# A change to a kernel

A Trainium2 kernel in raw Bass. Each change is traced through the code before it is run; then its result is given, and at the end why.

## The inputs

From the reference program:

~~~python
kernel_name = 'mk_macaron_d1_jaxref_r8_c54fbb'
_drawn_inputs = setup_inputs
def setup_inputs(seed: int=0):
    np.random.seed(seed)
    _w = jnp.asarray
    def _L0_attn_setup():
        import jax, jax.numpy as jnp
        import numpy as np
        key = jax.random.key(seed)
        ks = jax.random.split(key, 5)
        B, T, D = (4, 512, 128)
        x = jax.random.normal(ks[0], (B, T, D), dtype=jnp.float32)
        Wqkv = jax.random.normal(ks[1], (D, 3 * D), dtype=jnp.float32) * D ** (-0.5)
        bqkv = jax.random.normal(ks[2], (3 * D,), dtype=jnp.float32) * 0.02
        Wout = jax.random.normal(ks[3], (D, D), dtype=jnp.float32) * D ** (-0.5)
        bout = jax.random.normal(ks[4], (D,), dtype=jnp.float32) * 0.02
        return {'x': x, 'Wqkv': Wqkv, 'bqkv': bqkv, 'Wout': Wout, 'bout': bout}
    _L0_attn_in = _L0_attn_setup()
    def _L0_ffn_setup():
        import jax, jax.numpy as jnp
        import numpy as np
        N_EMBD = 128
        NUM_EXPERTS = 8
        TOP_K = 2
        D_FF = 4 * N_EMBD
        B, S = (4, 256)
        key = jax.random.key(seed)
        ks = jax.random.split(key, 7)
        scale = lambda fan_in: 1.0 / np.sqrt(fan_in)
        x = jax.random.normal(ks[0], (B, S, N_EMBD), dtype=jnp.float32)
        W_router = jax.random.normal(ks[1], (N_EMBD, NUM_EXPERTS), dtype=jnp.float32) * scale(N_EMBD)
        b_router = jnp.zeros((NUM_EXPERTS,), dtype=jnp.float32)
        W1 = jax.random.normal(ks[2], (NUM_EXPERTS, N_EMBD, D_FF), dtype=jnp.float32) * scale(N_EMBD)
        b1 = jnp.zeros((NUM_EXPERTS, D_FF), dtype=jnp.float32)
        W2 = jax.random.normal(ks[3], (NUM_EXPERTS, D_FF, N_EMBD), dtype=jnp.float32) * scale(D_FF)
        b2 = jnpp = jnp.zeros((NUM_EXPERTS, N_EMBD), dtype=jnp.float32)
        return {'x': x, 'W_router': W_router, 'b_router': b_router, 'W1': W1, 'b1': b1, 'W2': W2, 'b2': b2}
    _L0_ffn_in = _L0_ffn_setup()
    _d = {'L0_attn_x': _L0_attn_in['x'], 'L0_attn_Wqkv': _L0_attn_in['Wqkv'], 'L0_attn_bqkv': _L0_attn_in['bqkv'], 'L0_attn_Wout': _L0_attn_in['Wout'], 'L0_attn_bout': _L0_attn_in['bout'], 'L0_ffn_W_router': _L0_ffn_in['W_router'], 'L0_ffn_b_router': _L0_ffn_in['b_router'], 'L0_ffn_W1': _L0_ffn_in['W1'], 'L0_ffn_b1': _L0_ffn_in['b1'], 'L0_ffn_W2': _L0_ffn_in['W2'], 'L0_ffn_b2': _L0_ffn_in['b2']}
    _x0 = _d['L0_attn_x']
    _d['L0_attn_x'] = jax.random.normal(jax.random.fold_in(jax.random.key(seed), 1), (4, 512, 128), dtype=_x0.dtype)
    del _x0
    return _d
def setup_inputs(seed=0):
    import zlib
    import numpy as np
    out = dict(_drawn_inputs(seed))
    spreads = {'L0_ffn_b_router': (0.0, 0.1), 'L0_ffn_b1': (0.0, 0.1), 'L0_ffn_b2': (0.0, 0.1)}
    factors = {'L0_attn_bqkv': 2.812}
    for name, (base, spread) in spreads.items():
        noise = np.random.default_rng([zlib.crc32(name.encode()), seed]).standard_normal(out[name].shape)
        drawn = base * np.exp(spread * noise) if base else spread * noise
        out[name] = jnp.asarray(drawn.astype(out[name].dtype))
    for name, factor in factors.items():
        out[name] = (out[name] * factor).astype(out[name].dtype)
    return out
~~~

## The kernel

This version passes the check below. Parts that the changes do not touch are left out, as marked.

~~~python
from contextlib import ExitStack
import concourse.bass as bass
from concourse import mybir
P = 128
F32 = mybir.dt.float32
F16 = mybir.dt.float16
I32 = mybir.dt.int32
ALU = mybir.AluOpType
ACT = mybir.ActivationFunctionType
AX_X = mybir.AxisListType.X
EPS = 1e-5
W_SCALE = 64.0
FAR = -3.0e38
def macaron(nc, x, w_qkv, b_qkv, w_out, b_out, w_router, b_router, w1, b1, w2, b2, out):
    BATCH, SEQ, D = x.shape
# ... lines 16 to 29 stand in the diff
    tok_rows = [nc.dram_tensor(f"tok_rows{k}", (BLOCK, 2 * D), F16, kind="Internal").ap() for k in range(NB)]
    slot_rows = [nc.dram_tensor(f"slot_rows{k}", (SLOT_TILES * P, D), F32, kind="Internal").ap() for k in range(NB)]
    with ExitStack() as ctx:
        def sb(name, shape, dt=F32):
            return ctx.enter_context(nc.sbuf_tensor(name, shape, dt))
        def sem(name):
            return ctx.enter_context(nc.semaphore(name))
        bank = [ctx.enter_context(nc.psum_tensor(f"bank{i}", [P, 512], F32)) for i in range(8)]
        def bank16(i):
            return bank[i][:, :].bitcast(F16)
        res = sb("res", [P, BATCH * TB, D])
        ident = sb("ident", [P, P])
        ident16 = sb("ident16", [P, P], F16)
        before16 = sb("before16", [P, P], F16)
        ones16 = sb("ones16", [P, P], F16)
# ... lines 45 to 50 stand in the diff
        w1_raw = sb("w1_raw", [P, E, FF])
        w2_raw = sb("w2_raw", [P, E, CH, D])
        w1_s = sb("w1_s", [P, E, 2, FF], F16)
        w2_s = sb("w2_s", [P, E, CH, 2, D], F16)
        wr = sb("wr", [P, E])
# ... lines 56 to 60 left out
        b_o = sb("b_o", [P, D])
# ... lines 62 to 69 left out
        xn = sb("xn", [P, NT, D])
        x_s = sb("x_s", [P, NB, NT, 2, D], F16)
        xnT = sb("xnT", [P, NT * P])
# ... lines 73 to 93 left out
        sp_f = sb("sp_f", [P, 2, NT * 2])
        t3 = sb("t3", [P, SLOT_TILES, E])
        eid_f = sb("eid_f", [P, SLOT_TILES])
        eid = sb("eid", [P, NB, SLOT_TILES], I32)
        tile_oh = sb("tile_oh", [P, NT * 2, SLOT_TILES], F16)
        tile_id = sb("tile_id", [P, NT * 2, SLOT_TILES], F16)
        pos_oh = sb("pos_oh", [P, NT * 2, P], F16)
        ids = sb("ids", [P, NB, SLOT_TILES], I32)
        got = sb("got", [P, NG, 2 * D], F16)
        xT = sb("xT", [P, 2, 2 * D], F16)
        hid = sb("hid", [P, 2, FF])
        h_s = sb("h_s", [P, 2, 2, FF], F16)
        y_lo = sb("y_lo", [P, 2, D])
# ... lines 107 to 113 stand in the diff
        kv = sb("kv", [P, TB, 2 * D])
        k_sq = sb("k_sq", [P, TB, D])
        k_ss = sb("k_ss", [P, TB])
        r_k = sb("r_k", [P, TB])
        r_q = sb("r_q", [P, TB])
# ... lines 119 to 125 stand in the diff
        w1_in = [sem(f"w1_in{e}") for e in range(E)]
        w2_in = [sem(f"w2_in{e}") for e in range(E)]
        consts = sem("consts")
# ... lines 129 to 135 left out
        r_xn = sem("r_xn")
        r_hi = sem("r_hi")
        r_lo = sem("r_lo")
        r_store = [sem(f"r_store{k}") for k in range(NB)]
        r_T = sem("r_T")
        r_xT = sem("r_xT")
        r_lg = sem("r_lg")
# ... lines 143 to 148 left out
        r_oh = sem("r_oh")
        r_ids = sem("r_ids")
        r_idc = sem("r_idc")
        r_eid = sem("r_eid")
        f_got = [sem(f"f_got{i}") for i in range(NG)]
        f_T = sem("f_T")
        f_xT = sem("f_xT")
        f_m1 = sem("f_m1")
        f_hid = sem("f_hid")
        f_hs = sem("f_hs")
        f_m2 = sem("f_m2")
        f_y = sem("f_y")
        f_st = [sem(f"f_st{i}") for i in range(NY)]
        c_got = [sem(f"c_got{t}") for t in range(NT)]
        c_done = sem("c_done")
        a_n = sem("a_n")
        a_T = sem("a_T")
# ... lines 166 to 170 left out
        a_p = sem("a_p")
        a_ss = sem("a_ss")
        a_sum = sem("a_sum")
# ... lines 174 to 179 stand in the diff
        a_kk = sem("a_kk")
        out_st = sem("out_st")
        def stored_all(eng, n):
# ... lines 183 to 188 stand in the diff
            for b in range(BATCH):
                sp.dma_start(res[:, b * TB:(b + 1) * TB, :], x_v[b]).then_inc(x_in[b], 16)
                if b == 0:
                    sp.dma_start(wr[:, :], w_router).then_inc(small_in, 16)
                    sp.dma_start(b_r[:, :], b_router.rearrange("(a n) -> a n", a=1).to_broadcast((P, E))).then_inc(small_in, 16)
            for e in range(E):
                sp.dma_start(w1_raw[:, e, :], w1[e]).then_inc(w1_in[e], 16)
            def store_tokens(n):
                k = n % NB
                for b in range(BB):
                    sp.wait_ge(r_lo, n * BB + b + 1)
                    sp.dma_start(tok_rows[k].rearrange("(b p j) d -> b p (j d)", b=BB, j=TB)[b],
                                 x_s[:, k, b * TB:(b + 1) * TB, :, :].rearrange("p t h d -> p (t h d)")).then_inc(r_store[k], 16)
            def store_slots(n):
                k = n % NB
                for j in range(SLOT_TILES):
                    q = n * SLOT_TILES + j
                    sp.wait_ge(f_y, q + 1)
                    sp.dma_start(slot_rows[k][j * P:(j + 1) * P, :], y_sb[:, q % NY, :]).then_inc(f_st[q % NY], 16)
# ... lines 208 to 212 left out
            for b in range(BATCH):
                sp.wait_ge(c_done, (LAYERS - 1) * BATCH + b + 1)
                sp.dma_start(out_v[b], res[:, b * TB:(b + 1) * TB, :]).then_inc(out_st, 16)
            sp.wait_ge(out_st, 16 * BATCH)
        @block.gpsimd
        def _(pool):
            g = nc.gpsimd
            g.memset(ident[:, :], 0.0).then_inc(consts, 1)
            g.memset(ones16[:, :], 1.0).then_inc(consts, 1)
            g.memset(ones[:, :], 1.0).then_inc(consts, 1)
            g.memset(t2[:, :, :], 1.0).then_inc(consts, 1)
            pool.wait_ge(consts, 4)
            g.affine_select(out=ident[:, :], in_=ident[:, :], compare_op=ALU.not_equal, fill=1.0, base=0,
                            pattern=[[-1, P]], channel_multiplier=1).then_inc(consts, 1)
            pool.wait_ge(consts, 5)
            g.tensor_copy(ident16[:, :], ident[:, :]).then_inc(consts, 1)
            g.affine_select(out=before16[:, :], in_=ones16[:, :], compare_op=ALU.is_gt, fill=0.0, base=0,
                            pattern=[[1, P]], channel_multiplier=-1).then_inc(consts, 1)
            g.affine_select(out=before_e[:, :, :], in_=t2[:, :, :], compare_op=ALU.is_gt, fill=0.0, base=0,
                            pattern=[[1, E], [-1, E]], channel_multiplier=0).then_inc(consts, 1)
            g.iota(iota_pos[:, :], [[1, P]], base=0, channel_multiplier=0,
                   allow_small_or_imprecise_dtypes=True).then_inc(consts, 1)
            g.iota(iota_tile[:, :], [[1, SLOT_TILES]], base=0, channel_multiplier=0,
                   allow_small_or_imprecise_dtypes=True).then_inc(consts, 1)
            g.iota(prio[:, :], [[-1, E]], base=E, channel_multiplier=0,
# ... lines 238 to 243 stand in the diff
            for e in range(E):
                pool.wait_ge(w2_scaled, e + 1)
                pool.wait_ge(w2_hi, e + 1)
                g.tensor_tensor(w2_s[:, e, :, 1, :], w2_raw[:, e, :, :], w2_s[:, e, :, 0, :], ALU.subtract).then_inc(w2_lo, 1)
            def dispatch(n, j):
                k, q = n % NB, n * SLOT_TILES + j
                if j == 0:
                    pool.wait_ge(r_idc, n + 1)
                    pool.wait_ge(r_store[k], 16 * BB * (n // NB + 1))
                if q >= NG:
                    pool.wait_ge(f_T, q - NG + 1)
                g.indirect_dma_start(got[:, q % NG, :], None, tok_rows[k],
                                     bass.IndirectOffsetOnAxis(ap=ids[:, k, j:j + 1], axis=0)).then_inc(f_got[q % NG], 16)
            def bring_back(n, i):
                k, t, c = n % NB, i // 2, i % 2
                if i == 0:
                    stored_all(pool, n)
                if c == 0 and n:
# ... lines 262 to 291 stand in the diff
                act.wait_ge(w2_scaled, e + 1)
                s.activation(w2_s[:, e, :, 0, :], w2_raw[:, e, :, :], ACT.Copy).then_inc(w2_hi, 1)
            roots = [0]
            def root_act(cols):
# ... lines 296 to 316 stand in the diff
            def tokens_T(q):
                act.wait_ge(f_T, q + 1)
                if q >= 2:
                    act.wait_ge(f_m1, q - 1)
                s.activation(xT[:, q % 2, :], bank16(4 + q % 2)[:, 0:2 * D], ACT.Copy).then_inc(f_xT, 1)
            def hidden(q, e):
                act.wait_ge(f_m1, q + 1)
                if q >= 2:
                    act.wait_ge(f_hs, q - 1)
                for c in range(CH):
                    r = s.activation(hid[:, q % 2, c * P:(c + 1) * P], bank[q % 2][:, c * P:(c + 1) * P], ACT.Relu,
                                     bias=bias_cols[:, bass.ds(e * CH + c, 1)], scale=1.0 / W_SCALE)
                r.then_inc(f_hid, 1)
            def experts(n):
                act.wait_ge(r_eid, n + 1)
                tokens_T(n * SLOT_TILES)
                for j in range(SLOT_TILES):
# ... lines 334 to 347 stand in the diff
                bq = bias_cols[:, E * CH:E * CH + 1]
                s.activation(q32[:, :], bank[0][:, :], ACT.Identity, bias=bq).then_inc(a_qe, 1)
                s.activation(q_sq[:, :], bank[0][:, :], ACT.Square, bias=bq).then_inc(a_qe, 1)
                act.wait_ge(a_kv, 2 * b + 2)
                if b:
                    act.wait_ge(a_kk, TB * b)
                for t in range(TB):
# ... lines 355 to 380 stand in the diff
            count = [0]
            def link(ins):
                count[0] += 1
                ins.then_inc(chain, 1)
                dve.wait_ge(chain, count[0])
# ... lines 386 to 394 left out
            def moments(src, tiles):
                cols = slice(tiles[0], tiles[-1] + 1)
                for t in tiles:
                    r = v.bn_stats(stats[:, t, :], src(t))
                link(r)
                for t in tiles:
                    r = v.bn_aggr(mv[:, t, :], stats[:, t, :])
                link(r)
                v.tensor_scalar(sq[:, cols], mv[:, cols, 1], EPS, None, ALU.add).then_inc(root_of, 1)
            def normalise(src, tiles, dst, done):
                cols = slice(tiles[0], tiles[-1] + 1)
                link(inverse_root(rstd[:, cols], cols))
# ... lines 407 to 430 stand in the diff
                dve.wait_ge(r_lg, (n + 1) * BB)
                link(v.tensor_tensor(lg[:, :, :], bank[4][:, 0:NT * E].rearrange("p (t e) -> p t e", e=E),
                                     b_r[:, :].unsqueeze(1).to_broadcast((P, NT, E)), ALU.add))
                for c in range(2):
                    link(v.tensor_reduce(top[:, c, :], lg[:, :, :], AX_X, ALU.max))
                    link(v.tensor_tensor(t0[:, :, :], lg[:, :, :], top[:, c, :].unsqueeze(2).to_broadcast((P, NT, E)), ALU.is_equal))
                    link(v.tensor_tensor(t1[:, :, :], t0[:, :, :], pri, ALU.mult))
                    link(v.tensor_reduce(pr[:, :], t1[:, :, :], AX_X, ALU.max))
                    link(v.tensor_tensor(oh[:, c, :, :], pri, pr[:, :].unsqueeze(2).to_broadcast((P, NT, E)), ALU.is_equal))
                    if c == 0:
                        link(v.scalar_tensor_tensor(out=lg[:, :, :], in0=oh[:, 0, :, :], scalar=FAR, in1=lg[:, :, :],
                                                    op0=ALU.mult, op1=ALU.add))
                v.tensor_tensor(mask16[:, :, :], oh[:, 0, :, :], oh[:, 1, :, :], ALU.add).then_inc(r_mask, 1)
                v.tensor_tensor(dlt[:, :], top[:, 1, :], top[:, 0, :], ALU.subtract).then_inc(r_dlt, 1)
            def weights(n):
                k = n % NB
                dve.wait_ge(r_ex, n + 1)
                link(v.tensor_scalar(den[:, :], ex[:, k, :], 1.0, None, ALU.add))
                link(v.reciprocal(den[:, :], den[:, :]))
                v.tensor_scalar(wgt[:, k, 0, :], den[:, :], 0.5, None, ALU.mult)
                link(v.scalar_tensor_tensor(out=wgt[:, k, 1, :], in0=den[:, :], scalar=0.5, in1=ex[:, k, :],
                                            op0=ALU.mult, op1=ALU.mult))
            def place(n):
# ... lines 454 to 466 left out
                link(v.tensor_copy(slot_i[:, k, :, :], slot[:, :, :]))
                flat = slot_i[:, k, :, :].rearrange("p t c -> p (t c)")
                v.tensor_scalar(sp_i[:, 0, :], flat, 7, None, ALU.arith_shift_right)
                link(v.tensor_scalar(sp_i[:, 1, :], flat, P - 1, None, ALU.bitwise_and))
                link(v.tensor_copy(sp_f[:, :, :], sp_i[:, :, :]))
# ... lines 472 to 479 stand in the diff
                                tok_id[:, :, :].rearrange("p t c -> p (t c)").unsqueeze(2).to_broadcast((P, I, SLOT_TILES)),
                                ALU.mult).then_inc(r_oh, 1)
                link(v.tensor_tensor(t3[:, :, :], iota_tile[:, :].unsqueeze(2).to_broadcast((P, SLOT_TILES, E)),
                                     start[:, :].unsqueeze(1).to_broadcast((P, SLOT_TILES, E)), ALU.is_ge))
                link(v.tensor_reduce(eid_f[:, :], t3[:, :, :], AX_X, ALU.add))
                v.tensor_scalar(eid[:, k, :], eid_f[:, :], -1.0, None, ALU.add).then_inc(r_eid, 1)
                dve.wait_ge(r_ids, n + 1)
                v.tensor_copy(ids[:, k, :], bank[5][:, 256:256 + SLOT_TILES]).then_inc(r_idc, 1)
            def split_hidden(q):
                dve.wait_ge(f_hid, q + 1)
# ... lines 490 to 492 left out
                v.tensor_tensor(h_s[:, q % 2, 1, :], hid[:, q % 2, :], h_s[:, q % 2, 0, :], ALU.subtract).then_inc(f_hs, 1)
            def expert_out(q, e):
                dve.wait_ge(f_m2, q + 1)
                if q >= 2:
                    dve.wait_ge(f_y, q - 1)
                ps = bank[2 + q % 2]
                link(v.scalar_tensor_tensor(out=y_lo[:, q % 2, :], in0=ps[:, D:2 * D], scalar=1.0 / W_SCALE,
                                            in1=b_2[:, bass.ds(e, 1), :].rearrange("p a d -> p (a d)"),
                                            op0=ALU.mult, op1=ALU.add))
                if q >= NY:
                    dve.wait_ge(f_st[q % NY], 16 * (q // NY))
                v.scalar_tensor_tensor(out=y_sb[:, q % NY, :], in0=ps[:, 0:D], scalar=1.0 / W_SCALE, in1=y_lo[:, q % 2, :],
                                       op0=ALU.mult, op1=ALU.add).then_inc(f_y, 1)
            def experts(n):
                split_hidden(n * SLOT_TILES)
                for j in range(SLOT_TILES):
# ... lines 509 to 516 stand in the diff
                    dve.wait_ge(c_got[t], 32 * (n + 1))
                    v.scalar_tensor_tensor(out=part[:, t, :], in0=back[:, t, 0, :], scalar=wgt[:, k, 0, t:t + 1],
                                           in1=res[:, k * NT + t, :], op0=ALU.mult, op1=ALU.add).then_inc(chain, 1)
                    count[0] += 1
                dve.wait_ge(chain, count[0])
                for t in range(b * TB, (b + 1) * TB):
# ... lines 523 to 536 stand in the diff
                                    b_kv[:, :].unsqueeze(1).to_broadcast((P, 2, 2 * D)), ALU.add).then_inc(a_kv, 1)
                dve.wait_ge(a_kv, 2 * b + 2)
                if b:
# ... lines 540 to 543 left out
                inverse_root(r_k[:, :], cols).then_inc(a_p, 1)
                dve.wait_ge(a_p, b + 1)
                dve.wait_ge(a_ss, b + 1)
                v.tensor_copy(sq[:, cols], bank[3][:, 0:TB]).then_inc(root_of, 1)
                link(inverse_root(r_q[:, :], cols))
                dve.wait_ge(a_sum, b + 1)
                link(v.tensor_copy(kv_sum[:, :], bank[4][:, 0:1]))
# ... lines 551 to 610 stand in the diff
                mm(bank[5][:, 0:NT * E], before16[:, :], m, start=True, stop=False, skip_group_check=True)
                for s in range(1, NT):
                    mm(bank[5][:, s * E:NT * E], ones16[:, :], m[:, 0:(NT - s) * E], start=False, stop=(s == NT - 1), skip_group_check=True)
                for t in range(NT):
                    r = mm(bank[4][:, 256:256 + E], ones16[:, :], m[:, t * E:(t + 1) * E], start=(t == 0), stop=(t == NT - 1))
                r.then_inc(r_pre, 1)
                pe.wait_ge(r_oh, 2 * (n + 1))
                for i in range(2 * NT):
                    r = mm(bank[5][:, 256:256 + SLOT_TILES], pos_oh[:, i, :], tile_id[:, i, :], start=(i == 0), stop=(i == 2 * NT - 1))
# ... lines 620 to 634 stand in the diff
                    w = [w1_s[:, bass.ds(e, 1), h, c * P:(c + 1) * P].rearrange("p a f -> p (a f)") for h in range(2)]
                    mm(o, w[0], x_hi, start=True, stop=False)
                    mm(o, w[0], x_lo, start=False, stop=False)
                    r = mm(o, w[1], x_hi, start=False, stop=True)
# ... lines 639 to 646 stand in the diff
                    mm(o[:, 0:2 * D], h_s[:, q % 2, 0, c * P:(c + 1) * P], w, start=(c == 0), stop=False, skip_group_check=True)
                    r = mm(o[:, 0:D], h_s[:, q % 2, 1, c * P:(c + 1) * P], w[:, 0:D], start=False, stop=(c == CH - 1), skip_group_check=True)
                r.then_inc(f_m2, 1)
# ... lines 650 to 675 stand in the diff
                    pe.wait_ge(a_kv, 2 * b)
                mm(bank[0][:, :], wqkv[:, 0:D], a_xT[:, :], start=True, stop=True).then_inc(a_q, 1)
                for t in range(TB):
                    r = mm(bank[1 + t // 2][:, (t % 2) * 2 * D:(t % 2 + 1) * 2 * D], a_xT[:, t * P:(t + 1) * P], wqkv[:, D:3 * D],
# ... lines 680 to 682 left out
                if b:
                    pe.wait_ge(a_res, b)
                for t in range(TB):
                    r = mm(bank[3][:, t:t + 1], q_sq[:, t * P:(t + 1) * P], ones[:, :], start=True, stop=True)
                r.then_inc(a_ss, 1)
                pe.wait_ge(a_p, b + 1)
                for t in range(TB):
                    r = mm(bank[4][:, 0:1], kxv[:, t, :], r_k[:, t:t + 1], start=(t == 0), stop=(t == TB - 1))
                r.then_inc(a_sum, 1)
                pe.wait_ge(a_w, b + 1)
# ... lines 693 to 726 stand in the diff
    import numpy as _np
    import concourse.bacc as _bacc
# ... lines 729 to 740 left out
~~~

## The check

Each version is built for the chip and then run in the instruction-level simulator with its race detector on. The run must end, and the outputs must be finite and agree with the reference within bounds. A version can fail by a data race, a semaphore race, a deadlock, NaN or inf, wrong values, a read of memory that it has not written, or a refusal by the build. The simulator fills memory that was never written with NaN and refuses most reads of bytes that still belong to an earlier tile. The race detector takes semaphore waits and drains, with what follows from them, as order. Queue order serves between TensorE's matmuls and transposes, except in the row-tile case below; on another engine it does not order a compute instruction's write after an earlier compute instruction's read, whatever the distance. It also counts as data races, when nothing orders them, two engines on one PSUM bank and 32-partition quadrant, reads included; two matmuls from different row tiles of one tiling mode into one bank and quadrant; and two Pool instructions in which different Q7 cores both read or both write the same 16 partitions, the cores being counted from each operand's start partition. A wait on an engine's compute instruction covers its earlier compute instructions. Most reads of SBUF or PSUM bytes last written under another tensor's name are refused, padding included.

## Change 1, to the kernel above

~~~diff
--- before.py
+++ after.py
@@ -16,14 +16,14 @@
     E, _, FF = w1.shape
     CH = FF // P
     TB = SEQ // P
-    NB = 2
+    NB = 1
     LAYERS = 2
     BB = BATCH // NB
     NT = BB * TB
     BLOCK = NT * P
     SLOT_TILES = (2 * BLOCK + E * (P - 1)) // P
     GROUP = TB * D
-    NG, NY = 4, 4
+    NG, NY = 8, 4
     assert D == P and BATCH % NB == 0
     x_v = x.rearrange("b (p j) d -> b p j d", j=TB)
     out_v = out.rearrange("b (p j) d -> b p j d", j=TB)
@@ -45,6 +45,7 @@
         ones = sb("ones", [P, 1])
         iota_pos = sb("iota_pos", [P, P])
         iota_tile = sb("iota_tile", [P, SLOT_TILES])
+        iota16 = sb("iota16", [P, P], F16)
         prio = sb("prio", [P, E])
         tok_id = sb("tok_id", [P, NT, 2])
         before_e = sb("before_e", [P, E, E])
@@ -107,7 +108,7 @@
         y_sb = sb("y_sb", [P, NY, D])
         back = sb("back", [P, NT, 2, D])
         part = sb("part", [P, NT, D])
-        a_xn = sb("a_xn", [P, TB, D])
+        a_xn = sb("a_xn", [P, 2, TB, D])
         a_xT = sb("a_xT", [P, TB * P])
         q32 = sb("q32", [P, TB * P])
         q_sq = sb("q_sq", [P, TB * P])
@@ -119,7 +120,7 @@
         kxv = sb("kxv", [P, TB, D])
         kv_sum = sb("kv_sum", [P, 1])
         wout_b = sb("wout_b", [P, D])
-        res_b = sb("res_b", [P, TB, D])
+        res_b = sb("res_b", [P, 2, TB, D])
         x_in = [sem(f"x_in{b}") for b in range(BATCH)]
         small_in = sem("small_in")
         bias_in = sem("bias_in")
@@ -174,6 +175,7 @@
         a_w = sem("a_w")
         a_y = sem("a_y")
         a_res = sem("a_res")
+        a_rb = sem("a_rb")
         root_of = sem("root_of")
         rooted = sem("rooted")
         chain = sem("chain")
@@ -183,6 +185,11 @@
             done = (n + 1) * SLOT_TILES
             for i in range(NY):
                 eng.wait_ge(f_st[i], 16 * ((done - i + NY - 1) // NY))
+        LOAD = 8
+        def load_experts(engine, n, j):
+            return nc.values_load_multi_w_load_instructions(
+                eid[0:1, n % NB, j:min(j + LOAD, SLOT_TILES)], engines=(engine,), min_val=0, max_val=E - 1,
+                skip_runtime_bounds_check_because="an expert is a count of at most E starts, less one")[1]
         block = ctx.enter_context(nc.Block())
         @block.sync
         def _(sp):
@@ -238,6 +245,8 @@
                    allow_small_or_imprecise_dtypes=True).then_inc(consts, 1)
             g.iota(tok_id[:, :, :], [[SEQ, BB], [1, TB], [0, 2]], base=0, channel_multiplier=TB,
                    allow_small_or_imprecise_dtypes=True).then_inc(consts, 1)
+            pool.wait_ge(consts, 12)
+            g.tensor_copy(iota16[:, :], iota_pos[:, :]).then_inc(consts, 1)
             for e in range(E):
                 pool.wait_ge(w2_in[e], 16)
                 g.tensor_scalar(w2_raw[:, e, :, :], w2_raw[:, e, :, :], W_SCALE, None, ALU.mult).then_inc(w2_scaled, 1)
@@ -262,30 +271,24 @@
                     pool.wait_ge(c_done, (n - 1) * BB + t // TB + 1)
                 g.indirect_dma_start(back[:, t, c, :], None, slot_rows[k],
                                      bass.IndirectOffsetOnAxis(ap=slot_i[:, k, t, c:c + 1], axis=0)).then_inc(c_got[t], 16)
-            for layer in range(LAYERS):
-                first, second = layer * NB, layer * NB + 1
+            for n in range(LAYERS * NB):
                 for j in range(SLOT_TILES):
-                    dispatch(first, j)
-                lead = SLOT_TILES - 2 * NT
-                for j in range(SLOT_TILES):
-                    dispatch(second, j)
-                    if j >= lead:
-                        bring_back(first, j - lead)
+                    dispatch(n, j)
                 for i in range(2 * NT):
-                    bring_back(second, i)
+                    bring_back(n, i)
         @block.scalar
         def _(act):
             s = nc.scalar
             act.dma_start(bias_rows[0:E * CH, :], b1.rearrange("e (c p) -> (e c) p", p=P)).then_inc(bias_in, 16)
             act.dma_start(bias_rows[E * CH:E * CH + 1, :], b_qkv[0:D].rearrange("(a n) -> a n", a=1)).then_inc(bias_in, 16)
-            for e in range(E):
-                act.dma_start(w2_raw[:, e, :, :], w2[e].rearrange("(c p) d -> p c d", p=P)).then_inc(w2_in[e], 16)
             act.dma_start(wqkv[:, :], w_qkv).then_inc(bias_in, 16)
             act.dma_start(wout[:, :], w_out).then_inc(bias_in, 16)
             act.dma_start(b_kv[:, :], b_qkv[D:3 * D].rearrange("(a n) -> a n", a=1).to_broadcast((P, 2 * D))).then_inc(bias_in, 16)
             act.dma_start(b_o[:, :], b_out.rearrange("(a n) -> a n", a=1).to_broadcast((P, D))).then_inc(bias_in, 16)
             act.dma_start(b_2[:, :, :].rearrange("p e d -> p (e d)"),
                           b2.rearrange("(a e) d -> a (e d)", a=1).to_broadcast((P, E * D))).then_inc(bias_in, 16)
+            for e in range(E):
+                act.dma_start(w2_raw[:, e, :, :], w2[e].rearrange("(c p) d -> p c d", p=P)).then_inc(w2_in[e], 16)
             def split_weights(e):
                 act.wait_ge(w1_in[e], 16)
                 s.activation(w1_s[:, e, 0, :], w1_raw[:, e, :], ACT.Copy, scale=W_SCALE).then_inc(w1_hi, 1)
@@ -296,21 +299,19 @@
                 roots[0] += 1
                 act.wait_ge(root_of, roots[0])
                 s.activation(root[:, cols], sq[:, cols], ACT.Sqrt).then_inc(rooted, 1)
-            def route_front(n):
-                k = n % NB
-                for b in range(BB):
-                    root_act(slice(b * TB, (b + 1) * TB))
-                for b in range(BB):
-                    g0 = n * BB + b
-                    tt = slice(b * TB, (b + 1) * TB)
-                    act.wait_ge(r_xn, g0 + 1)
-                    if n >= NB:
-                        act.wait_ge(r_store[k], 16 * BB * (n // NB))
-                    s.activation(x_s[:, k, tt, 0, :], xn[:, tt, :], ACT.Copy).then_inc(r_hi, 1)
-                    act.wait_ge(r_T, g0 + 1)
-                    if n:
-                        act.wait_ge(r_lg, (n - 1) * BB + b + 1)
-                    s.activation(xnT[:, b * GROUP:(b + 1) * GROUP], bank[6 + b % 2][:, :], ACT.Copy).then_inc(r_xT, 1)
+            def route_root(b):
+                root_act(slice(b * TB, (b + 1) * TB))
+            def route_front(n, b):
+                k, g0 = n % NB, n * BB + b
+                tt = slice(b * TB, (b + 1) * TB)
+                act.wait_ge(r_xn, g0 + 1)
+                if n >= NB:
+                    act.wait_ge(r_store[k], 16 * BB * (n // NB))
+                s.activation(x_s[:, k, tt, 0, :], xn[:, tt, :], ACT.Copy).then_inc(r_hi, 1)
+                act.wait_ge(r_T, g0 + 1)
+                if n:
+                    act.wait_ge(r_lg, (n - 1) * BB + b + 1)
+                s.activation(xnT[:, b * GROUP:(b + 1) * GROUP], bank[6 + b % 2][:, :], ACT.Copy).then_inc(r_xT, 1)
             def route_exp(n):
                 act.wait_ge(r_dlt, n + 1)
                 s.activation(ex[:, n % NB, :], dlt[:, :], ACT.Exp).then_inc(r_ex, 1)
@@ -334,14 +335,16 @@
                     q = n * SLOT_TILES + j
                     if j + 1 < SLOT_TILES:
                         tokens_T(q + 1)
-                    e = act.value_load(eid[0:1, n % NB, j:j + 1], min_val=0, max_val=E - 1)
-                    hidden(q, e)
-            def attention(b):
+                    if j % LOAD == 0:
+                        e_of = load_experts(mybir.EngineType.Activation, n, j)
+                    hidden(q, e_of[j % LOAD])
+            def attention_front(b):
                 root_act(slice(0, TB))
                 act.wait_ge(a_T, b + 1)
                 if b:
                     act.wait_ge(a_kvm, b)
                 s.activation(a_xT[:, :], bank[6 + b % 2][:, :], ACT.Copy).then_inc(a_xTc, 1)
+            def attention_back(b):
                 act.wait_ge(a_q, b + 1)
                 if b:
                     act.wait_ge(a_y, b)
@@ -355,26 +358,26 @@
                     s.activation(k_sq[:, t, :], kv[:, t, 0:D], ACT.Square, accum_out=k_ss[:, t:t + 1]).then_inc(a_kk, 1)
                 root_act(slice(0, TB))
                 root_act(slice(0, TB))
+            for b in range(BB):
+                route_root(b)
+            for b in range(BB):
+                route_front(0, b)
             act.wait_ge(bias_T, 1)
             s.activation(bias_cols[:, :], bank[5][:, 0:E * CH + 1], ACT.Copy).then_inc(bias_ok, 1)
             act.wait_ge(bias_ok, 1)
-            route_front(0)
-            for e in range(E // 2):
+            for e in range(E):
                 split_weights(e)
             route_exp(0)
-            route_front(1)
-            for e in range(E // 2, E):
-                split_weights(e)
+            experts(0)
+            attention_front(0)
+            for b in range(BATCH):
+                if b + 1 < BATCH:
+                    attention_front(b + 1)
+                attention_back(b)
+                route_root(b)
+                route_front(1, b)
             route_exp(1)
-            experts(0)
             experts(1)
-            for k in range(NB):
-                for b in range(BB):
-                    attention(k * BB + b)
-                route_front(NB + k)
-                route_exp(NB + k)
-            experts(NB)
-            experts(NB + 1)
         @block.vector
         def _(dve):
             v = nc.vector
@@ -407,24 +410,22 @@
                 for t in tiles:
                     r = v.tensor_scalar(dst(t), src(t), mv[:, t, 0:1], rstd[:, t:t + 1], ALU.subtract, ALU.mult)
                 r.then_inc(done, 1)
-            def route_front(n):
-                k, layer = n % NB, n // NB
-                for b in range(BB):
-                    if layer == 0:
-                        dve.wait_ge(x_in[k * BB + b], 16)
-                    moments(lambda t: res[:, k * NT + t, :], range(b * TB, (b + 1) * TB))
-                for b in range(BB):
-                    if n:
-                        dve.wait_ge(r_T, (n - 1) * BB + b + 1)
-                        dve.wait_ge(r_hi, (n - 1) * BB + b + 1)
-                        dve.wait_ge(r_lo, (n - 1) * BB + b + 1)
-                    normalise(lambda t: res[:, k * NT + t, :], range(b * TB, (b + 1) * TB), lambda t: xn[:, t, :], r_xn)
-                for b in range(BB):
-                    g0 = n * BB + b
-                    tt = slice(b * TB, (b + 1) * TB)
-                    dve.wait_ge(r_hi, g0 + 1)
-                    dve.wait_ge(r_xn, g0 + 1)
-                    v.tensor_tensor(x_s[:, k, tt, 1, :], xn[:, tt, :], x_s[:, k, tt, 0, :], ALU.subtract).then_inc(r_lo, 1)
+            def route_moments(n, b):
+                if n == 0:
+                    dve.wait_ge(x_in[b], 16)
+                moments(lambda t: res[:, t, :], range(b * TB, (b + 1) * TB))
+            def route_front(n, b):
+                k = n % NB
+                if n:
+                    dve.wait_ge(r_T, (n - 1) * BB + b + 1)
+                    dve.wait_ge(r_hi, (n - 1) * BB + b + 1)
+                    dve.wait_ge(r_lo, (n - 1) * BB + b + 1)
+                normalise(lambda t: res[:, t, :], range(b * TB, (b + 1) * TB), lambda t: xn[:, t, :], r_xn)
+            def route_low(n, b):
+                k, g0 = n % NB, n * BB + b
+                tt = slice(b * TB, (b + 1) * TB)
+                dve.wait_ge(r_hi, g0 + 1)
+                v.tensor_tensor(x_s[:, k, tt, 1, :], xn[:, tt, :], x_s[:, k, tt, 0, :], ALU.subtract).then_inc(r_lo, 1)
             def choose(n):
                 k = n % NB
                 pri = prio[:, :].unsqueeze(1).to_broadcast((P, NT, E))
@@ -472,8 +473,9 @@
                 I = 2 * NT
                 if n:
                     dve.wait_ge(r_ids, n)
-                v.tensor_tensor(pos_oh[:, :, :], iota_pos[:, :].unsqueeze(1).to_broadcast((P, I, P)),
-                                sp_f[:, 1, :].unsqueeze(2).to_broadcast((P, I, P)), ALU.is_equal).then_inc(r_oh, 1)
+                for i in range(I):
+                    r = v.tensor_scalar(pos_oh[:, i, :], iota16[:, :], sp_f[:, 1, i:i + 1], None, ALU.is_equal)
+                r.then_inc(r_oh, 1)
                 link(v.tensor_tensor(tile_oh[:, :, :], iota_tile[:, :].unsqueeze(1).to_broadcast((P, I, SLOT_TILES)),
                                      sp_f[:, 0, :].unsqueeze(2).to_broadcast((P, I, SLOT_TILES)), ALU.is_equal))
                 v.tensor_tensor(tile_id[:, :, :], tile_oh[:, :, :],
@@ -509,8 +511,9 @@
                     q = n * SLOT_TILES + j
                     if j + 1 < SLOT_TILES:
                         split_hidden(q + 1)
-                    e = dve.value_load(eid[0:1, n % NB, j:j + 1], min_val=0, max_val=E - 1)
-                    expert_out(q, e)
+                    if j % LOAD == 0:
+                        e_of = load_experts(mybir.EngineType.DVE, n, j)
+                    expert_out(q, e_of[j % LOAD])
             def combine(n, b):
                 k = n % NB
                 for t in range(b * TB, (b + 1) * TB):
@@ -523,14 +526,17 @@
                     r = v.scalar_tensor_tensor(out=res[:, k * NT + t, :], in0=back[:, t, 1, :], scalar=wgt[:, k, 1, t:t + 1],
                                                in1=part[:, t, :], op0=ALU.mult, op1=ALU.add)
                 r.then_inc(c_done, 1)
-            def attention(b):
+            def attention_front(b):
                 rt = slice(b * TB, (b + 1) * TB)
+                moments(lambda t: res[:, b * TB + t, :], range(TB))
+                if b >= 2:
+                    dve.wait_ge(a_T, b - 1)
+                normalise(lambda t: res[:, b * TB + t, :], range(TB), lambda t: a_xn[:, b % 2, t, :], a_n)
+                if b >= 2:
+                    dve.wait_ge(a_res, b - 1)
+                v.tensor_tensor(res_b[:, b % 2, :, :], res[:, rt, :], b_o[:, :].unsqueeze(1).to_broadcast((P, TB, D)), ALU.add).then_inc(a_rb, 1)
+            def attention_back(b):
                 cols = slice(0, TB)
-                moments(lambda t: res[:, b * TB + t, :], range(TB))
-                if b:
-                    dve.wait_ge(a_T, b)
-                normalise(lambda t: res[:, b * TB + t, :], range(TB), lambda t: a_xn[:, t, :], a_n)
-                v.tensor_tensor(res_b[:, :, :], res[:, rt, :], b_o[:, :].unsqueeze(1).to_broadcast((P, TB, D)), ALU.add)
                 for h in range(2):
                     dve.wait_ge(a_kvm, b + 1)
                     v.tensor_tensor(kv[:, 2 * h:2 * h + 2, :], bank[1 + h][:, :].rearrange("p (t n) -> p t n", t=2),
@@ -551,60 +557,66 @@
                 if b:
                     dve.wait_ge(a_y, b)
                 v.tensor_scalar(wout_b[:, :], wout[:, :], kv_sum[:, 0:1], None, ALU.mult).then_inc(a_w, 1)
+                dve.wait_ge(a_rb, b + 1)
                 dve.wait_ge(a_y, b + 1)
                 for t in range(TB):
                     r = v.scalar_tensor_tensor(out=res[:, b * TB + t, :], in0=bank[5][:, t * D:(t + 1) * D],
-                                               scalar=r_q[:, t:t + 1], in1=res_b[:, t, :], op0=ALU.mult, op1=ALU.add)
+                                               scalar=r_q[:, t:t + 1], in1=res_b[:, b % 2, t, :], op0=ALU.mult, op1=ALU.add)
                 r.then_inc(a_res, 1)
                 dve.wait_ge(a_res, b + 1)
             def split_w1(e):
                 dve.wait_ge(w1_hi, e + 1)
                 v.scalar_tensor_tensor(out=w1_s[:, e, 1, :], in0=w1_raw[:, e, :], scalar=W_SCALE,
                                        in1=w1_s[:, e, 0, :], op0=ALU.mult, op1=ALU.subtract).then_inc(w1_lo, 1)
-            dve.wait_ge(consts, 12)
+            dve.wait_ge(consts, 13)
             dve.wait_ge(small_in, 32)
-            for n in range(NB):
-                route_front(n)
-                choose(n)
-                place(n)
-                weights(n)
-                for e in range(n * E // NB, (n + 1) * E // NB):
-                    split_w1(e)
+            for b in range(BB):
+                route_moments(0, b)
+            for b in range(BB):
+                route_front(0, b)
+            for b in range(BB):
+                route_low(0, b)
+            choose(0)
+            place(0)
+            weights(0)
+            for e in range(E):
+                split_w1(e)
+            dve.wait_ge(bias_in, 16 * 7)
             experts(0)
-            dve.wait_ge(bias_in, 16 * 7)
+            def bring_in(b):
+                combine(0, b)
+                dve.wait_ge(c_done, b + 1)
+                attention_front(b)
+            bring_in(0)
+            for b in range(BATCH):
+                if b + 1 < BATCH:
+                    bring_in(b + 1)
+                attention_back(b)
+                route_moments(1, b)
+                route_front(1, b)
+                route_low(1, b)
+            choose(1)
+            place(1)
+            weights(1)
             experts(1)
-            for k in range(NB):
-                for b in range(BB):
-                    combine(k, b)
-                    dve.wait_ge(c_done, k * BB + b + 1)
-                    attention(k * BB + b)
-                route_front(NB + k)
-                choose(NB + k)
-                place(NB + k)
-                weights(NB + k)
-            for k in range(NB):
-                experts(NB + k)
-            for k in range(NB):
-                for b in range(BB):
-                    combine(NB + k, b)
+            for b in range(BB):
+                combine(1, b)
         @block.tensor
         def _(pe):
             mm = nc.tensor.matmul
-            def route_logits(n):
-                for b in range(BB):
-                    g0 = n * BB + b
-                    pe.wait_ge(r_xn, g0 + 1)
-                    if n:
-                        pe.wait_ge(r_xT, (n - 1) * BB + b + 1)
-                    for t in range(TB):
-                        r = nc.tensor.transpose(bank[6 + b % 2][:, t * P:(t + 1) * P], xn[:, b * TB + t, :], ident[:, :])
-                    r.then_inc(r_T, 1)
-                for b in range(BB):
-                    g0 = n * BB + b
-                    pe.wait_ge(r_xT, g0 + 1)
-                    for t in range(b * TB, (b + 1) * TB):
-                        r = mm(bank[4][:, t * E:(t + 1) * E], xnT[:, t * P:(t + 1) * P], wr[:, :], start=True, stop=True)
-                    r.then_inc(r_lg, 1)
+            def route_turn(n, b):
+                g0 = n * BB + b
+                pe.wait_ge(r_xn, g0 + 1)
+                if g0 >= 2:
+                    pe.wait_ge(r_xT, g0 - 1)
+                for t in range(TB):
+                    r = nc.tensor.transpose(bank[6 + b % 2][:, t * P:(t + 1) * P], xn[:, b * TB + t, :], ident[:, :])
+                r.then_inc(r_T, 1)
+            def route_logits(n, b):
+                pe.wait_ge(r_xT, n * BB + b + 1)
+                for t in range(b * TB, (b + 1) * TB):
+                    r = mm(bank[4][:, t * E:(t + 1) * E], xnT[:, t * P:(t + 1) * P], wr[:, :], start=True, stop=True)
+                r.then_inc(r_lg, 1)
             def route_place(n):
                 pe.wait_ge(r_mask, n + 1)
                 m = mask16[:, :, :].rearrange("p t e -> p (t e)")
@@ -620,15 +632,11 @@
                 r.then_inc(r_ids, 1)
             def tokens_T(q):
                 pe.wait_ge(f_got[q % NG], 16 * (q // NG + 1))
-                if q >= 2:
-                    pe.wait_ge(f_xT, q - 1)
                 for h in range(2):
                     r = nc.tensor.transpose(bank16(4 + q % 2)[:, h * D:(h + 1) * D], got[:, q % NG, h * D:(h + 1) * D], ident16[:, :])
                 r.then_inc(f_T, 1)
             def product1(q, e):
                 pe.wait_ge(f_xT, q + 1)
-                if q >= 2:
-                    pe.wait_ge(f_hid, q - 1)
                 x_hi, x_lo = xT[:, q % 2, 0:D], xT[:, q % 2, D:2 * D]
                 for c in range(CH):
                     o = bank[q % 2][:, c * P:(c + 1) * P]
@@ -639,8 +647,6 @@
                 r.then_inc(f_m1, 1)
             def product2(q, e):
                 pe.wait_ge(f_hs, q + 1)
-                if q >= 2:
-                    pe.wait_ge(f_y, q - 1)
                 o = bank[2 + q % 2]
                 for c in range(CH):
                     w = w2_s[:, bass.ds(e, 1), c, :, :].rearrange("p a h d -> p (a h d)")
@@ -650,26 +656,31 @@
             def experts(n):
                 q0, k = n * SLOT_TILES, n % NB
                 pe.wait_ge(r_eid, n + 1)
-                pe.wait_ge(r_idc, (n // NB + 1) * NB)
+                pe.wait_ge(r_idc, n + 1)
                 tokens_T(q0)
-                e_next = pe.value_load(eid[0:1, k, 0:1], min_val=0, max_val=E - 1)
+                e_of = load_experts(mybir.EngineType.PE, n, 0)
                 tokens_T(q0 + 1)
-                product1(q0, e_next)
+                product1(q0, e_of[0])
+                e = e_of[0]
                 for j in range(SLOT_TILES):
-                    e = e_next
                     if j + 2 < SLOT_TILES:
                         tokens_T(q0 + j + 2)
                     if j + 1 < SLOT_TILES:
-                        e_next = pe.value_load(eid[0:1, k, j + 1:j + 2], min_val=0, max_val=E - 1)
-                        product1(q0 + j + 1, e_next)
-                    product2(q0 + j, e)
-            def attention(b):
+                        if (j + 1) % LOAD == 0:
+                            after = load_experts(mybir.EngineType.PE, n, j + 1)
+                        else:
+                            after = e_of
+                        product1(q0 + j + 1, after[(j + 1) % LOAD])
+                    product2(q0 + j, e_of[j % LOAD])
+                    e_of = after
+            def attention_turn(b):
                 pe.wait_ge(a_n, b + 1)
                 if b >= 2:
                     pe.wait_ge(a_xTc, b - 1)
                 for t in range(TB):
-                    r = nc.tensor.transpose(bank[6 + b % 2][:, t * P:(t + 1) * P], a_xn[:, t, :], ident[:, :])
+                    r = nc.tensor.transpose(bank[6 + b % 2][:, t * P:(t + 1) * P], a_xn[:, b % 2, t, :], ident[:, :])
                 r.then_inc(a_T, 1)
+            def attention(b):
                 pe.wait_ge(a_xTc, b + 1)
                 if b:
                     pe.wait_ge(a_qe, 2 * b)
@@ -693,34 +704,32 @@
                 for t in range(TB):
                     r = mm(bank[5][:, t * D:(t + 1) * D], q32[:, t * P:(t + 1) * P], wout_b[:, :], start=True, stop=True)
                 r.then_inc(a_y, 1)
-            pe.wait_ge(consts, 12)
+            pe.wait_ge(consts, 13)
+            pe.wait_ge(small_in, 32)
+            for b in range(BB):
+                route_turn(0, b)
+                if b:
+                    route_logits(0, b - 1)
+            route_logits(0, BB - 1)
             pe.wait_ge(bias_in, 16 * 7)
             R = E * CH + 1
             nc.tensor.transpose(bank[5][:, 0:R], bias_rows[:, :], ident[0:R, 0:R]).then_inc(bias_T, 1)
-            pe.wait_ge(small_in, 32)
             pe.wait_ge(bias_ok, 1)
-            for n in range(NB):
-                if n:
-                    pe.wait_ge(r_idc, n)
-                route_logits(n)
-                route_place(n)
+            route_place(0)
             pe.wait_ge(w1_lo, E)
             pe.wait_ge(w2_lo, E)
             experts(0)
+            pe.wait_ge(f_y, SLOT_TILES)
+            attention_turn(0)
+            for b in range(BATCH):
+                attention(b)
+                if b + 1 < BATCH:
+                    pe.wait_ge(r_xT, BB + b) if b else None
+                    attention_turn(b + 1)
+                route_turn(1, b)
+                route_logits(1, b)
+            route_place(1)
             experts(1)
-            for k in range(NB):
-                for b in range(BB):
-                    n = k * BB + b
-                    if n == 0:
-                        pe.wait_ge(f_y, NB * SLOT_TILES)
-                    elif b == 0:
-                        pe.wait_ge(r_idc, NB + k)
-                    attention(n)
-                pe.wait_ge(a_res, (k + 1) * BB)
-                route_logits(NB + k)
-                route_place(NB + k)
-            for k in range(NB):
-                experts(NB + k)
 _INS = ['L0_attn_x', 'L0_attn_Wqkv', 'L0_attn_bqkv', 'L0_attn_Wout', 'L0_attn_bout', 'L0_ffn_W_router',
         'L0_ffn_b_router', 'L0_ffn_W1', 'L0_ffn_b1', 'L0_ffn_W2', 'L0_ffn_b2']
 def kernel(**inputs):
~~~

### Trace

1. The diff, hunk by hunk.
 - Constants: NB 2→1, so BB=4, NT=16, BLOCK=2048, SLOT_TILES=(4096+1016)//128=39. NG 4→8.
 - New `iota16`. `a_xn` and `res_b` get two halves. New semaphore `a_rb`.
 - `load_experts` reads up to 8 expert ids at once from `eid`.
 - Pool: a 13th `consts` increment, with one dispatch and bring-back loop per layer.
 - ACT: `w2_raw` loads move after the seven `bias_in` loads. `route_front` and `attention` are split into parts, and the main order is new.
 - DVE: the same splits. `pos_oh` is made by 32 `tensor_scalar` calls, and `bring_in` is added.
 - PE: `route_turn`/`route_logits` and `attention_turn`/`attention` are split. Waits on `f_xT`, `f_hid` and `f_y` are removed, and the main order is new.

2. Constants and space. Per partition, w1_raw, w2_raw, w1_s and w2_s are 16 KiB each, 64 KiB in all. `back` is 16 KiB; res, xn, x_s, xnT, part and pos_oh are 8 KiB each; got is 4 KiB. The named growth is far from the roughly 208 KiB usable. PSUM: logits take 128 columns of bank 4, counts 256:264, ids 256:295 of bank 5. All fit.

3. `consts`. Pool makes four memsets, ident, ident16, before16, before_e, iota_pos, iota_tile, prio and tok_id: 12. `pool.wait_ge(consts, 12)` precedes the copy to `iota16`, and DVE waits 13. The new operand is written before its read. `pos_oh` takes an SBUF input and a [P,1] fp32 scalar, an ordinary form.

4. Do the removed PE waits leave a bank open? `tokens_T(q+2)` overwrites the bank of q after `product1(q)`, which waited `f_xT, q + 1`. `product1(q+2)` overwrites bank q%2 after `product2(q)`, which waited `f_hs, q + 1`; DVE makes that increment after `f_hid, q + 1`. `product2(q+2)` waits f_hs ≥ q+3. On DVE, `split_hidden(q+2)` is issued after `expert_out(q)`, and a wait on an engine's compute instruction covers its earlier compute ones. All three removals are closed within a block. Between layers, `pe.wait_ge(f_y, SLOT_TILES)` and `r_idc, n + 1` intervene.

5. `load_experts`: slices start at 0, 8, 16, 24 and 32, the last holding 7 ids for tiles 32..38. PE loads the next set at j+1=8, keeps the old one for `product2`, then assigns `e_of = after`. PE and ACT wait `r_eid`; DVE's loads follow a wait on `f_hid`, which ACT makes after `r_eid`. The indices are right.

6. First routing. ACT: four roots, then `route_front(0,b)`. DVE: four moments, four normalises, four lows. PE: turn 0, turn 1, logits 0, turn 2 (r_xT ≥ 1), logits 1, turn 3 (r_xT ≥ 2), logits 2, logits 3. Each wait has its increment ahead of it on the other queue. Then `bias_T`, `bias_ok`, `route_place(0)`. ACT's eight `split_weights` need only loads and Pool's scaling. Experts(0) can start and run through 39 tiles.

7. Attention, trip b=0, queue by queue.
 - ACT: `attention_front(0)` waits a_T ≥ 1. In the loop, `attention_front(1)` comes before `attention_back(0)`. It runs `root_act`, then `act.wait_ge(a_T, b + 1)`, that is a_T ≥ 2.
 - PE: `attention_turn(0)` makes a_T=1. Then `attention(0)` runs whole, and only after it `attention_turn(1)`, the source of a_T=2.
 - DVE: `bring_in(0)`, `bring_in(1)`, then `attention_back(0)`. With n counting from b=1, `bring_in(1)` needs no a_T because `if b >= 2` guards it, so a_n=2 is reached.

8. Can PE finish `attention(0)` while ACT sits at a_T ≥ 2? PE gets through a_xTc ≥ 1 and the Q and KV matmuls. Then bank 3 is formed from `q_sq`, which ACT writes in `attention_back(0)`. Next `pe.wait_ge(a_p, b + 1)` needs a_p=1. DVE increments a_p at `inverse_root(r_k...)`, whose input is the root of the key squares. ACT makes these, `k_ss` and the first `root_act`, in `attention_back(0)`. Even past that, `pe.wait_ge(a_w, b + 1)` needs DVE's `inverse_root(r_q...)`, the second root there. ACT has not reached either.

9. Do unseen lines matter? The body of `inverse_root` and the lines before a_p are left out. In `normalise` no printed line waits for `rooted`, yet root is ACT's product, so `inverse_root` is the place where its wait can stand. The two printed `root_act` calls in `attention_back` pair with two `root_of` increments on DVE. Without such waits the data would be unordered in the passing version. So the ring holds: ACT waits for PE's second a_T, PE waits inside attention(0) for DVE's a_p, and DVE waits for ACT's `attention_back(0)`.

10. Could a_T=2 come from elsewhere? Only `attention_turn` increments it. In the old order ACT ran `attention(b)` whole per b, so the wait for b+1 came after the root work for b; the ring is new.

11. Remaining place, bank 4. `route_logits(1,0)` writes columns 0:32, which `choose(1)` reads only after all four batches. Yet `attention(1)` to `attention(3)` write `bank[4][:, 0:1]` with start=True. Column 0, the logit of tile 0 for expert 0, would become the kv sum. The writes are all PE's, in order, and DVE's kv_sum read is before a_w, so no race results, just wrong routing for up to 128 tokens. This place lies beyond the point where the run stops.

12. Weighing. The ring of steps 7 to 9 is met in the first attention trip on every schedule, before any layer-1 logit. The overwrite of step 11 would give wrong values only if the run got further. The forecast is a hang: ACT on a_T ≥ 2, PE in attention(0), DVE in attention_back(0).

Verdict before the run: it deadlocks (chance of passing: 3 in 100).

### Result

The version deadlocked.

~~~text
DeadlockException: Deadlock detected!
simulate(): machine quiescent with 45 timeline(s) still parked — deadlock:
  core 0 I-153: parked on SemWait { wait: SyncWait { sync_type: semaphore, id: 132, ant_name: Some("r_lo"), wait_mode: sem_ge_imm, wait_value: Some(5), wait_reg: None }, receive_overhead_ns: 0 }
  core 0 I-2283: parked on SemWait { wait: SyncWait { sync_type: semaphore, id: 184, ant_name: Some("a_T"), wait_mode: sem_ge_imm, wait_value: Some(2), wait_reg: None }, receive_overhead_ns: 4 }
  core 0 I-4812: parked on SemWait { wait: SyncWait { sync_type: semaphore, id: 200, ant_name: Some("a_kk"), wait_mode: sem_ge_imm, wait_value: Some(4), wait_reg: None }, receive_overhead_ns: 7 }
  core 0 I-559: parked on SemWait { wait: SyncWait { sync_type: semaphore, id: 145, ant_name: Some("r_idc"), wait_mode: sem_ge_imm, wait_value: Some(2), wait_reg: None }, receive_overhead_ns: 8 }
  core 0 I-9446: parked on SemWait { wait: SyncWait { sync_type: semaphore, id: 187, ant_name: Some("a_qe"), wait_mode: sem_ge_imm, wait_value: Some(2), wait_reg: None }, receive_overhead_ns: 29 }
[cut]
~~~

## Trying a fix

Steps 7 to 9 found it: I-2283 is ACT at `a_T` 2, I-4812 DVE at `a_kk` 4, and I-9446 likely PE at `a_qe` 2. `attention_turn(b + 1)` must precede `attention(b)`. Step 11's overwrite of bank 4 column 0 needs a free column.

~~~diff
--- before.py
+++ after.py
@@ -554,5 +554,5 @@
                 link(inverse_root(r_q[:, :], cols))
                 dve.wait_ge(a_sum, b + 1)
-                link(v.tensor_copy(kv_sum[:, :], bank[4][:, 0:1]))
+                link(v.tensor_copy(kv_sum[:, :], bank[4][:, 320:321]))
                 if b:
                     dve.wait_ge(a_y, b)
@@ -699,5 +699,5 @@
                 pe.wait_ge(a_p, b + 1)
                 for t in range(TB):
-                    r = mm(bank[4][:, 0:1], kxv[:, t, :], r_k[:, t:t + 1], start=(t == 0), stop=(t == TB - 1))
+                    r = mm(bank[4][:, 320:321], kxv[:, t, :], r_k[:, t:t + 1], start=(t == 0), stop=(t == TB - 1))
                 r.then_inc(a_sum, 1)
                 pe.wait_ge(a_w, b + 1)
@@ -723,8 +723,8 @@
             attention_turn(0)
             for b in range(BATCH):
-                attention(b)
                 if b + 1 < BATCH:
                     pe.wait_ge(r_xT, BB + b) if b else None
                     attention_turn(b + 1)
+                attention(b)
                 route_turn(1, b)
                 route_logits(1, b)
~~~

PE now makes `a_T` b+2 before `attention(b)`; its `a_n` comes from `bring_in(b + 1)`, ahead of `attention_back(b)` on DVE. ACT's `a_kvm` wait needs only the first matmuls of `attention(b)`. Banks 6 and 7 stay guarded by `a_xTc` and `r_xT`. Column 320 is clear of logits and counts, whose data `start=True` leaves alone. The main risk is an unseen fault in the second layer, which has not yet run. Chance of passing: 83 in 100.

The patched version passed the check.

The run confirms the reordered turn; the bank 4 move was not tried alone, and nothing ran on a chip. The patch cures the fault and keeps ACT's hoist, but `attention(b)` now follows the wait for `a_n` b+2 wherever `b + 1 < BATCH`. "Steps 7 to 9 found it" is too wide: step 9 names `a_p`. That the parked `a_qe` wait is PE's, and the `a_kk` wait DVE's, rests on left-out lines.

## Why change 1 failed

An in-order queue cannot pass a wait whose increment depends on its own later work; this follows from the code and the message. Before the change ACT ran each `attention(b)` whole, so it asked for the next turn only after the work that PE needed. A chip would hang too: the Trainium skill's page on debugging hangs lists unsatisfiable semaphore waits as a cause.

The trace in hindsight. The forecast was right. Step 7 decided it by setting ACT's wait against PE's late `attention_turn(1)`. Step 9 is false in "PE waits inside attention(0) for DVE's a_p": the message has a wait on `a_qe`, which ACT supplies, so the ring likely has two members, ACT and PE, and DVE only hangs on it. Step 9's guess about `inverse_root` rested on left-out lines and was not needed; of its "two `root_of` increments on DVE" in `attention_back` only one is printed. The waits on `a_qe` and `a_kk` that the message names are also left out: the printed `pe.wait_ge(a_qe, 2 * b)` and `act.wait_ge(a_kk, TB * b)` ask for 2 and 4 only at b=1, past the point where PE and ACT stopped.

Step 11's overwrite of bank 4 column 0 is sound from the code, but no run showed it. The patched version removes it by moving the kv sum to `bank[4][:, 320:321]`.

To carry over. When a software-pipelined stage is hoisted ahead on one engine, as `attention_front(b + 1)` was on ACT, check that the engine producing its input issues that production ahead of any work needing the hoisting engine's later stage.
